# A change to a kernel

A Trainium2 kernel in raw Bass. Each change is traced through the code before it is run; then its result is given, and at the end why.

## The inputs

From the reference program:

~~~python
kernel_name = 'mk_gnn_resnorm_d4_gnn_r8_8fa63c'
~~~

The reference program's inputs, by name, type and shape:

~~~text
x: float32 [6250, 128]
src: int32 [106250]
dst: int32 [106250]
edge_attr_128: float32 [106250, 128]
edge_attr_16: float32 [106250, 16]
edge_attr_64: float32 [106250, 64]
L0_gnn_eps: float32 [4]
L0_gnn_W1: float32 [4, 128, 128]
L0_gnn_b1: float32 [4, 128]
L0_gnn_bn1_g: float32 [4, 128]
L0_gnn_bn1_b: float32 [4, 128]
L0_gnn_W2: float32 [4, 128, 128]
L0_gnn_b2: float32 [4, 128]
L0_gnn_bn2_g: float32 [4, 128]
L0_gnn_bn2_b: float32 [4, 128]
L0_gnn_obn_g: float32 [4, 128]
L0_gnn_obn_b: float32 [4, 128]
L0_gnn_ln_g: float32 [128]
L0_gnn_ln_b: float32 [128]
L0_gnn_fp_W1: float32 [128, 256]
L0_gnn_fp_b1: float32 [256]
L0_gnn_fp_ln1_g: float32 [256]
L0_gnn_fp_ln1_b: float32 [256]
L0_gnn_fp_W2: float32 [256, 128]
L0_gnn_fp_b2: float32 [128]
L0_gnn_fp_ln2_g: float32 [128]
L0_gnn_fp_ln2_b: float32 [128]
L1_gnn_W_S_w: float32 [128, 128]
L1_gnn_W_S_b: float32 [128]
L1_gnn_W_T_w: float32 [128, 128]
L1_gnn_W_T_b: float32 [128]
L1_gnn_T_w: float32 [128, 64]
L1_gnn_T_b: float32 [128]
L2_gnn_We: float32 [16, 128]
L2_gnn_be: float32 [128]
L2_gnn_W1: float32 [4, 128, 128]
L2_gnn_b1: float32 [4, 128]
L2_gnn_W2: float32 [4, 128, 128]
L2_gnn_b2: float32 [4, 128]
L2_gnn_gamma: float32 [4, 128]
L2_gnn_beta: float32 [4, 128]
L3_gnn_WQ: float32 [128, 128]
L3_gnn_WK: float32 [128, 128]
L3_gnn_WV: float32 [128, 128]
L3_gnn_WE: float32 [128, 128]
L3_gnn_bn_gamma: float32 [128]
L3_gnn_bn_beta: float32 [128]
~~~

## The kernel

This version passes the check below. Parts that the changes do not touch are left out, as marked.

~~~python
from contextlib import ExitStack
import numpy as np
import concourse.bass as bass
from concourse import mybir
F32, I32 = mybir.dt.float32, mybir.dt.int32
ALU, ACT = mybir.AluOpType, mybir.ActivationFunctionType
ds = bass.ds
N, E, D = 6250, 106250, 128
P = 128
LAYERS = 4
HEADS = 8
DH = D // HEADS
# ... lines 13 to 15 left out
TILES = -(-N // P)
BUCKETS = TILES + 1
NODES_PAD = BUCKETS * P
PER = 4
RING = 4
COLS = -(-E // (P * PER * RING)) * PER * RING
E_PAD = COLS * P
CHUNKS = (E + TILES * (P - 1)) // P + -(-(E_PAD - E) // P)
CHUNKS = -(-CHUNKS // (PER * RING)) * PER * RING
SLOTS = CHUNKS * P
LEAD = 3
LOOK = PER * RING
TCOLS = -(-CHUNKS // P)
GROUPS = CHUNKS // PER
TRIPS = GROUPS // RING
LOADS = COLS // PER // RING
TAIL = CHUNKS - COLS + PER
NT = 125
NTILES = N // NT
BLK = 2 * NT
NBLK = N // BLK
SLOTS_PS = 5
# ... lines 38 to 43 stand in the diff
    at, where = 0, {}
    for name, width in (("w1", LAYERS * D), ("w2", LAYERS * D), ("v1", LAYERS * D), ("v2", LAYERS * D),
                        ("f1", 2 * D), ("f2", 2 * D), ("ws", D), ("wt", D), ("we", D), ("kv", 2 * D), ("q", D)):
        where[name] = at
        at += width
    return where, at
def row_columns():
    at, where = 0, {}
    for name, width in (("ln_g", D), ("ln_b", D), ("f_b1", 2 * D), ("f_g1", 2 * D), ("f_h1", 2 * D),
                        ("f_b2", D), ("f_g2", D), ("f_h2", D), ("v_b2", LAYERS * D), ("gamma", LAYERS * D),
                        ("beta", LAYERS * D), ("eps", LAYERS)):
# ... lines 55 to 57 left out
def feature_columns():
    names = [f"{n}{l}" for n in ("b1", "bn1_g", "bn1_b", "b2", "bn2_g", "bn2_b", "obn_g", "obn_b", "v_b1")
             for l in range(LAYERS)] + ["s_b", "bn_g", "bn_b"]
    return {n: i for i, n in enumerate(names)}, len(names)
W_AT, W_N = weight_columns()
R_AT, R_N = row_columns()
# ... lines 64 to 107 left out
def rolled(eng, count, body):
    body(0, True)
    if count > 1:
        with eng.Fori(1, count) as i:
            body(i, False)
class Chain:
    def __init__(self, eng, sem):
        self.eng, self.sem, self.n, self.base, self.k = eng, sem, 0, None, 0
# ... lines 116 to 121 left out
    def wait(self):
        self.eng.wait_ge(self.sem, self.n if self.base is None else self.base + self.k)
    def link(self, ins):
        self.mark(ins)
        self.wait()
    def trip(self, i, per):
        self.base, self.k = self.n + i * per, 0
    def leave(self, trips, per):
        assert self.k == per, (self.k, per)
        self.n, self.base = self.n + trips * per, None
def program(nc, A):
    ctx = ExitStack()
    with ctx:
        def sb(name, shape, dt=F32):
            return ctx.enter_context(nc.sbuf_tensor(name, shape, dt))
        def sem(name):
            return ctx.enter_context(nc.semaphore(name))
        rec_d = nc.dram_tensor("rec_d", [SLOTS, REC_D], F32).ap()
        rec_s = nc.dram_tensor("rec_s", [SLOTS, REC_S], F32).ap()
        tile_row = {w: nc.dram_tensor(f"tile_row_{w}", [TCOLS, P], I32).ap() for w in "ds"}
        table = {"x": A["x"], "out": A["out"],
                 "xg": nc.dram_tensor("x_table", [N, D], F32).ap(),
                 "kv": nc.dram_tensor("kv_table", [N, 2 * D], F32).ap()}
        big = sb("big", [P, 5 * NODES_PAD])
        weights = sb("weights", [P, W_N])
        rows = sb("rows", [P, R_N])
        feats = sb("feats", [P, C_N])
        attr_w = sb("attr_w", [A64 + 2, D])
        ea_w = sb("ea_w", [A16 + 1, D])
        idx = {w: sb(f"idx_{w}", [P, CHUNKS + LOOK], I32) for w in "ds"}
        node = {w: sb(f"node_{w}", [P, CHUNKS + LOOK]) for w in "ds"}
        tile_at = sb("tile_at", [1, TCOLS * P], I32)
        packed = {w: sb(f"packed_{w}", [1, LEAD + TCOLS * P // PER], I32) for w in "ds"}
        last_chunk = {w: sb(f"last_chunk_{w}", [1, BUCKETS], I32) for w in "ds"}
        gath = sb("gath", [P, RING, PER, D])
        onehot = sb("onehot", [P, RING, PER, P])
        idx_ring = sb("idx_ring", [P, RING, PER], I32)
        q_ring = sb("q_ring", [P, RING, PER], I32)
# ... lines 160 to 165 stand in the diff
        mv = sb("mv", [P, NTILES * 3])
        mv3 = mv[:, :].rearrange("p (t s) -> p t s", s=3)
        scale = sb("scale", [P, NTILES])
        shift = sb("shift", [P, NTILES])
        eps1 = sb("eps1", [P, LAYERS])
        small_i = sb("small_i", [P, 2, BUCKETS], I32)
        ps = ctx.enter_context(nc.psum_tensor("ps", [P, 8, 512], F32))
        before = onehot[:, 0, 0, :]
        ones = onehot[:, 0, 1, :]
        small = onehot[:, 1, :, :].rearrange("p k e -> p (k e)")[:, 0:8 * BUCKETS]\
            .rearrange("p (a b) -> p a b", b=BUCKETS)
        small_pack, small_tile = (onehot[0:1, 2, k:k + 2, :].rearrange("p k e -> p (k e)")[:, 0:TCOLS * P // PER]
# ... lines 178 to 185 left out
        def row(name, width=D):
            name, l = name if isinstance(name, tuple) else (name, 0)
            at = R_AT[name] + l * D
            return rows[0:NT, at:at + width]
# ... lines 190 to 192 left out
        def part_of_big(shape, start=None):
            if start is not None:
                at[0] = start
            n = int(np.prod(shape[1:]))
            v = big[0:shape[0], at[0]:at[0] + n]
            at[0] += n
            assert at[0] <= 5 * NODES_PAD
            if len(shape) == 4:
                v = v.rearrange("p (a b c) -> p a b c", a=shape[1], b=shape[2])
            elif len(shape) == 3:
                v = v.rearrange("p (a b) -> p a b", a=shape[1])
            return v
        meta_d = part_of_big([P, COLS, 2], HT * NODES_PAD).bitcast(I32)
        pos_d = part_of_big([P, COLS]).bitcast(I32)
        key = {w: part_of_big([P, COLS]).bitcast(I32) for w in "ds"}
# ... lines 208 to 216 stand in the diff
        attr_t = part_of_big([P, RING, PER * P])
        a16_t = gath[0:A16 + 1, :, :, :].rearrange("p r k e -> p r (k e)")
        blank = part_of_big([P, REC_D], RE * NODES_PAD)
        blank_s = part_of_big([P, REC_S])
        meta_in = {"d": part_of_big([P, CHUNKS, 2], NA * NODES_PAD).bitcast(I32),
                   "s": part_of_big([P, CHUNKS, 2], HT * NODES_PAD).bitcast(I32)}
        attr_r = part_of_big([P, RING, PER, A64 + 2], RE * NODES_PAD)
        ea_r = part_of_big([P, RING, PER, D], HT * NODES_PAD)
        msg_r = part_of_big([P, RING, PER, D])
        kv_r = part_of_big([P, RING, PER, 2 * D], NA * NODES_PAD)
        eh_r = part_of_big([P, RING, PER, D])
        spare = sb("spare", [P, COLS * 3 + RING * PER * REC_S])
        meta_s = spare[:, 0:2 * COLS].rearrange("p (c m) -> p c m", m=2).bitcast(I32)
        pos_s = spare[:, 2 * COLS:3 * COLS].bitcast(I32)
        rec2 = spare[:, 3 * COLS:].rearrange("p (r k w) -> p r k w", r=RING, k=PER)
        sc_r = spare[:, 0:RING * PER * D].rearrange("p (r h d) -> p r h d", r=RING, d=DH)
# ... lines 233 to 238 stand in the diff
        dve_chain = sem("dve_chain")
        score_chain = sem("score_chain")
        totals_ready = sem("totals_ready")
        sums_ready = sem("sums_ready")
        tiles_ready = sem("tiles_ready")
        ranked = sem("ranked")
        moved = sem("moved")
        blank_s_done = sem("blank_s_done")
        blanked = sem("blanked")
        att_in = [sem(f"att_in{q}") for q in range(RING)]
        att2_in = [sem(f"att2_in{q}") for q in range(RING)]
        rec_mm, silu_done, rec_ready = sem("rec_mm"), sem("silu_done"), sem("rec_ready")
        rec2_ready = sem("rec2_ready")
        rec_out = [sem(f"rec_out{q}") for q in range(RING)]
        rec2_out = [sem(f"rec2_out{q}") for q in range(RING)]
# ... lines 254 to 259 stand in the diff
        gathered = {k: [sem(f"gathered_{k}{q}") for q in range(RING)] for k in ("sum", "attr", "msg", "attn")}
        turned, turned_in, q_rows = sem("turned"), sem("turned_in"), sem("q_rows")
        pads_zero = sem("pads_zero")
        hidden_full, hidden_free = sem("hidden_full"), sem("hidden_free")
        added = sem("added")
        ln_fifth = sem("ln_fifth")
        edge_in = {k: [sem(f"edge_in_{k}{q}") for q in range(RING)] for k in ("attr", "msg", "attn")}
# ... lines 267 to 274 left out
        def walk(eng, **mine):
            seen = {}
            stage = [0]
            def do(kind, *args):
                names = [kind, (kind, args[0])] if kind == "edges" else [kind]
# ... lines 280 to 309 left out
            return [[((x >> (6 * k)) & (63 * P)).with_bounds(min_val=0, max_val=NODES_PAD - P)
                     for k in range(PER)] for x in v]
        def onehots_before(n):
            return n["edges"] * (GROUPS + 1)
        src_of = {"sum": "d", "attr": "s", "msg": "d", "attn": "d"}
        @block.sync
        def _(sp):
# ... lines 317 to 327 stand in the diff
                sp.wait_ge(tiles_ready, k + 1)
                with nc.allow_non_contiguous_dma(reason="a few hundred values"):
                    sp.dma_start(tile_row[w].rearrange("k p -> p k"), small_i_tiles).then_inc(moved, 16)
                sp.wait_ge(moved, 32 * k + 16)
                sp.dma_start(tile_at[:, :], tile_row[w].rearrange("k p -> (k p)").unsqueeze(0)).then_inc(moved, 16)
                sp.wait_ge(moved, 32 * k + 32)
                r, b = (rec_d, blank) if w == "d" else (rec_s, blank_s)
                tail = (rd if w == "d" else rs)[:, CHUNKS - TAIL:CHUNKS, :]
                sp.dma_start(tail, b.unsqueeze(1).to_broadcast([P, TAIL, b.shape[1]])).then_inc(blanked, 16)
                with sp.Fori(0, BUCKETS) as i:
                    c = sp.value_load(last_chunk[w][0:1, ds(i, 1)], min_val=0, max_val=SLOTS - P)
                    sp.wait_ge(blanked, 16 * (BUCKETS + 1) * k + 16 * i + 16)
                    sp.dma_start(r[ds(c, P), :], b).then_inc(blanked, 16)
# ... lines 341 to 346 stand in the diff
                def trip(i, first):
                    for q in range(RING):
                        if not first:
                            sp.wait_ge(rec_ready, RING * i + q - RING + 1)
                        cols = ds((i * RING + q) * PER * P, PER * P)
                        sp.dma_start(attr_t[:, q, :], A["attr128_t"][:, cols]).then_inc(att_in[q], 16)
                        sp.dma_start(a16_t[:, q, :], A["attr16_t"][:, cols]).then_inc(att_in[q], 16)
                rolled(sp, LOADS, trip)
                for q in range(RING):
                    sp.wait_ge(rec_out[q], 16 * PER * LOADS)
                sp.wait_ge(ranked, 2)
                sp.nop(nofuse=True).then_inc(stage_done, 1)
            def load_attr64():
                a64 = A["attr64"].rearrange("(c p) w -> p c w", p=P)
                def trip(i, first):
                    for q in range(RING):
                        if not first:
                            sp.wait_ge(rec2_out[q], 16 * PER * i)
                        sp.dma_start(rec2[:, q, :, 0:A64], a64[:, ds((i * RING + q) * PER, PER), :])\
                          .then_inc(att2_in[q], 16)
                rolled(sp, LOADS, trip)
            def load_meta(n, w):
                if w == "d":
                    src = rd[:, :, 2 * D:REC_D]
                else:
                    for q in range(RING):
                        sp.wait_ge(rec2_out[q], 16 * PER * LOADS)
                    src = rs[:, :, A64 + 2:REC_S]
                sp.dma_start(meta_in[w], src.bitcast(I32)).then_inc(meta_loaded, 16)
            def edges(n, way, tab, l):
                if way == "sum":
                    if l == 0:
                        prepare("s")
                        sp.nop(nofuse=True).then_inc(blank_s_done, 1)
# ... lines 381 to 385 left out
                with sp.Fori(0, TRIPS) as i:
                    for q in range(RING):
                        sp.wait_ge(idx_ready, base + RING * i + q + 1)
# ... lines 389 to 391 left out
            sp.wait_ge(stage_done, total)
        @block.gpsimd
        def _(pool):
# ... lines 395 to 407 left out
            def scatter_d(n):
                def trip(i, first):
                    for q in range(RING):
                        pool.wait_ge(rec_ready, RING * i + q + 1)
                        pool.nop(nofuse=True)
                        for k in range(PER):
                            pool.indirect_dma_start(
                                rec_d, bass.IndirectOffsetOnAxis(ap=idx_ring[:, q, k:k + 1], axis=0),
                                rec[:, q, k, :], None).then_inc(rec_out[q], 16)
                rolled(pool, LOADS, trip)
            def scatter_s(start, trips):
                def trip(i, first):
                    for q in range(RING):
                        g = RING * i + q
                        if not first:
                            pool.wait_ge(rec2_out[q], 16 * PER * i)
                            pool.nop(nofuse=True)
                        pool.tensor_copy(rec2[:, q, :, A64 + 2:REC_S].bitcast(I32), meta_s[:, ds(g * PER, PER), :])
                        pool.tensor_copy(q_ring[:, q, :], pos_s[:, ds(g * PER, PER)]).then_inc(pool_step, 1)
                        pool.wait_ge(pool_step, 2 + g + 1)
                        pool.wait_ge(att2_in[q], 16 * (i + 1))
                        pool.nop(nofuse=True)
                        for k in range(PER):
                            pool.indirect_dma_start(
                                rec_s, bass.IndirectOffsetOnAxis(ap=q_ring[:, q, k:k + 1], axis=0),
                                rec2[:, q, k, :], None).then_inc(rec2_out[q], 16)
# ... lines 434 to 438 left out
            def edges(n, way, tab, l):
# ... lines 440 to 455 left out
        def _(pe):
# ... lines 457 to 461 left out
            def scatter_d(n):
                def trip(i, first):
                    for q in range(RING):
                        pe.wait_ge(att_in[q], 32 * i + 32)
                        if not first or q >= 2:
                            pe.wait_ge(rec_ready, RING * i + q - 1)
                        for k in range(PER):
                            c = slice(k * P, (k + 1) * P)
                            pe.matmul(ps[:, q % 2, c], attr_t[:, q, c], weight("we"), start=True, stop=True)
                            last = pe.matmul(ps[:, 2 + q % 2, c], a16_t[:, q, c], ea_w[:, :], start=True, stop=True)
                        last.then_inc(rec_mm, 1)
# ... lines 473 to 478 left out
            def edges_attn():
                def q_of(g, q, at_, base):
                    pe.wait_ge(onehot_ready, base + g + 1)
                    for k in range(PER):
                        last = pe.transpose(ps[:, 4 + q % 2, k * P:(k + 1) * P], onehot[:, q, k, :], ident[:, :])
                    last.then_inc(turned, 1)
                    pe.wait_ge(turned_in, g + 1)
                    for k in range(PER):
                        last = pe.matmul(ps[:, 6 + q % 2, k * P:(k + 1) * P], oht_r[:, q % 2, k, :],
                                         big[:, ds(at_[k] + RE * NODES_PAD, P)], start=True, stop=True)
                    last.then_inc(q_rows, 1)
                def sums(g, q):
                    pe.wait_ge(attn_ready, g + 1)
                    for k in range(PER):
# ... lines 493 to 496 left out
                        last = pe.matmul(ps[:, at2, c + P:c + 2 * P], gath[:, q, k, :], onehot[:, q, k, :],
                                         start=True, stop=True)
                    last.then_inc(seg_done, 1)
                return q_of, sums
            def edges(n, way, tab, l):
                base, done = onehots_before(n), n["edges", way]
                if way == "attn":
                    q_of, sums = edges_attn()
                    q_of(0, 0, tiles_of(mybir.EngineType.PE, "d", 0, 1)[0], base)
                    def trip(i, first):
                        at_ = tiles_of(mybir.EngineType.PE, "d", i * RING + 1, RING)
                        for q in range(RING):
                            q_of(i * RING + q + 1, (q + 1) % RING, at_[q], base)
                            if not (first and q == 0):
                                sums(i * RING + q - 1, (q - 1) % RING)
# ... lines 512 to 514 left out
                with pe.Fori(0, TRIPS) as i:
                    for q in range(RING):
                        pe.wait_ge(onehot_ready, base + RING * i + q + 1)
                        if way in ("sum", "attr"):
                            pe.wait_ge(gathered[way][q], 16 * PER * (done * TRIPS + i + 1))
                        if way == "attr":
                            pe.wait_ge(edge_in[way][q], 16 * (done * TRIPS + i + 1))
                        if way == "msg":
                            pe.wait_ge(msg_ready, done * GROUPS + RING * i + q + 1)
                        src = msg_r if way == "msg" else gath
                        for k in range(PER):
                            c = slice(k * P, (k + 1) * P)
                            last = pe.matmul(ps[:, q, c], src[:, q, k, :], onehot[:, q, k, :], start=True, stop=True)
                            if way == "attr":
                                last = pe.matmul(ps[0:A64 + 2, RING + q, c], attr_r[:, q, k, :], onehot[:, q, k, :],
                                                 start=True, stop=True)
                        last.then_inc(seg_done, 1)
            def blocks(n, one, fixed=False, ready=None):
                base = n["blocks"] * NBLK
                def sweep(i, first):
                    for s in range(SLOTS_PS):
# ... lines 536 to 539 left out
                        one(i * SLOTS_PS + s, s).then_inc(mm_full, 1)
# ... lines 541 to 545 left out
            def linear(n, terms, func, bias, dst, g, b):
                def one(j, s):
                    for t, (w, src) in enumerate(terms):
                        k = P if w != "attr" else A64 + 2
                        lhs = attr_w[:, :] if w == "attr" else weight(w[0], w[1] * D)
                        last = pe.matmul(ps[:, s, 0:BLK], lhs, T(src, rows_=k)[:, ds(j * BLK, BLK)],
# ... lines 552 to 554 left out
            def to_nat(n, src, dst):
                def one(j, s):
                    for k in range(2):
                        last = pe.transpose(ps[0:NT, s, k * D:(k + 1) * D], T(src)[:, j * BLK + k * NT:j * BLK + (k + 1) * NT],
# ... lines 559 to 561 left out
            def to_t(n, src, w, off, dst):
                def one(j, s):
                    for k in range(2):
                        last = pe.transpose(ps[:, s, k * NT:(k + 1) * NT],
# ... lines 566 to 569 left out
            def linear_nat(n, terms, w, bias, dst):
                def one(j, s):
                    for k in range(2):
                        for t, (src, name, off) in enumerate(terms):
                            last = pe.matmul(ps[0:NT, s, k * w:(k + 1) * w], T(src)[:, j * BLK + k * NT:j * BLK + (k + 1) * NT],
# ... lines 575 to 577 left out
            def norm_linear(n, src, mid, w, bias, g, b):
                def one(j, s):
                    return pe.matmul(ps[:, s, 0:BLK], weight(w[0], w[1] * D), T(mid)[:, ds(j * BLK, BLK)],
                                     start=True, stop=True)
                blocks(n, one, ready=lambda j: pe.wait_ge(act_blk, n["applied"] * NBLK + j + 1))
            def norm_out(n, src, dst, func, tab):
                def one(j, s):
                    for k in range(2):
                        last = pe.transpose(ps[0:NT, s, k * D:(k + 1) * D],
                                            T(XT)[:, j * BLK + k * NT:j * BLK + (k + 1) * NT], ident[:, :])
                    return last
                blocks(n, one, fixed=True, ready=lambda j: pe.wait_ge(added, n["norm_out"] * NBLK + j + 1))
            def layer_norm(n, b, w, g, h, relu, to, tab, have):
# ... lines 591 to 598 left out
                def one(j, s):
                    for k in range(2):
                        at_ = b * NODES_PAD + (2 * j + k) * w
                        last = pe.transpose(ps[:, s, k * NT:(k + 1) * NT], big[0:NT, at_:at_ + D], ident[0:NT, 0:NT])
                    return last
                blocks(n, one, fixed=True, ready=ready)
            def conv(n, l):
# ... lines 606 to 610 left out
                def one(j, s):
# ... lines 612 to 614 left out
                    for k in range(2):
                        last = pe.matmul(ps[0:NT, s, k * D:(k + 1) * D],
# ... lines 617 to 621 left out
            def q_tiles(n, src, dst):
                pe.wait_ge(pads_zero, 1)
                def one(j, s):
                    for k in range(2):
                        c = (2 * j + k) * P
                        last = pe.matmul(ps[:, s, k * P:(k + 1) * P], T(src, NODES_PAD)[:, c:c + P], weight("q"),
# ... lines 628 to 634 left out
        def _(act):
            def scatter_d(n):
                def trip(i, first):
                    for q in range(RING):
                        g = RING * i + q
                        act.wait_ge(rec_mm, g + 1)
                        if not first:
                            act.wait_ge(rec_out[q], 16 * PER * i)
                        act.activation(rec[:, q, :, 0:D], ps[:, q % 2, :].rearrange("p (k f) -> p k f", f=D), ACT.Copy)
                        act.activation(rec[:, q, :, D:2 * D], ps[:, 2 + q % 2, :].rearrange("p (k f) -> p k f", f=D),
                                       ACT.Silu)
                        act.copy(rec[:, q, :, 2 * D:REC_D].bitcast(I32), meta_d[:, ds(g * PER, PER), :])
                        act.copy(idx_ring[:, q, :], pos_d[:, ds(g * PER, PER)]).then_inc(rec_ready, 1)
                rolled(act, LOADS, trip)
            def edges(n, way, tab, l):
                done = n["edges", way]
                if way == "msg":
                    with act.Fori(0, TRIPS) as i:
                        for q in range(RING):
                            act.wait_ge(msg_sum, done * GROUPS + RING * i + q + 1)
                            act.activation(msg_r[:, q, :, :], msg_r[:, q, :, :], ACT.Relu).then_inc(msg_ready, 1)
                if way == "attn":
                    def turn(g, q):
# ... lines 658 to 671 stand in the diff
            def attend(n):
                root(n, mv[:, 1:2])
            def evacuate(n, one, end):
                base = n["blocks"] * NBLK
                with act.Fori(0, SWEEPS) as i:
                    for s in range(SLOTS_PS):
                        act.wait_ge(mm_full, base + SLOTS_PS * i + s + 1)
                        one(i * SLOTS_PS + s, s).then_inc(mm_free, 1)
                if end:
                    act.wait_ge(mm_free, base + NBLK)
                    act.nop(nofuse=True).then_inc(stage_done, 1)
            def linear(n, terms, func, bias, dst, g, b):
                base = n["blocks"] * NBLK
                evacuate(n, lambda j, s: act.activation(T(dst)[:, ds(j * BLK, BLK)], ps[:, s, 0:BLK], func,
                                                        bias=feat(bias)), g is None)
                if g is not None:
                    root(n, mv[:, 1:2])
            def to_nat(n, src, dst):
                evacuate(n, lambda j, s: act.activation(
                    big[0:NT, ds(dst * NODES_PAD + j * 2 * D, 2 * D)], ps[0:NT, s, 0:2 * D], ACT.Copy), True)
            def to_t(n, src, w, off, dst):
                evacuate(n, lambda j, s: act.activation(T(dst)[:, ds(j * BLK, BLK)], ps[:, s, 0:BLK], ACT.Copy), True)
            def apply(dst, src, func, j):
                act.activation(T(dst)[:, ds(j * BLK, BLK)], T(src)[:, ds(j * BLK, BLK)], func,
                               bias=shift[:, 0:1], scale=scale[:, 0:1]).then_inc(act_blk, 1)
# ... lines 697 to 704 left out
            FIFTH = NTILES // 5
# ... lines 706 to 709 left out
            def end_of(n, tab):
                if tab is not None:
                    act.wait_ge(fifth_stored, 16 * 5 * (n["io_fifths"] + 1))
                act.nop(nofuse=True).then_inc(stage_done, 1)
# ... lines 714 to 732 left out
            def layer_norm(n, b, w, g, h, relu, to, tab, have):
# ... lines 734 to 748 left out
                def fifth(i, first):
                    for k in range(FIFTH):
                        t = big[0:NT, ds(b * NODES_PAD + k * w + i * (FIFTH * w), w)]
                        last = act.activation(t, t, ACT.Identity, bias=shift[0:NT, ds(i * FIFTH + k, 1)],
                                              scale=scale[0:NT, ds(i * FIFTH + k, 1)])
                    last.then_inc(ln_part, 1)
# ... lines 755 to 762 left out
            def conv(n, l):
                for j in range(NBLK):
                    act.wait_ge(hidden_full, n["conv"] * NBLK + j + 1)
                    act.activation(T(HT)[:, j * BLK:(j + 1) * BLK], hid(j), ACT.Silu,
                                   bias=feat(f"v_b1{l}")).then_inc(hidden_free, 1)
            def q_tiles(n, src, dst):
                evacuate(n, lambda j, s: act.activation(T(dst, NODES_PAD)[:, ds(j * 2 * P, 2 * P)],
                                                        ps[:, s, 0:2 * P], ACT.Copy), True)
            def store(n, b, tab, w):
                act.dma_start(table[tab].rearrange("(t p) w -> p t w", p=NT), nat(b, w)).then_inc(io_done, 16)
                act.wait_ge(io_done, 16 * (n["io"] + 1))
                act.nop(nofuse=True).then_inc(stage_done, 1)
            def load_x(n, b):
                act.dma_start(nat(b), A["x"].rearrange("(t p) w -> p t w", p=NT)).then_inc(io_done, 16)
                act.wait_ge(io_done, 16 * (n["io"] + 1))
                act.nop(nofuse=True).then_inc(stage_done, 1)
            walk(act, scatter_d=scatter_d, edges=edges, linear=linear, to_nat=to_nat, to_t=to_t,
                 norm_apply=norm_apply, norm_linear=norm_linear, norm_out=norm_out, layer_norm=layer_norm,
                 attend=attend, conv=conv, q_tiles=q_tiles, store=store, load_x=load_x)
        @block.vector
# ... lines 783 to 798 stand in the diff
                    last = dve.memset(node[w][:, CHUNKS:], -1.0)
                last.then_inc(stage_done, 1)
            def rank(n, w):
                k = "ds".index(w)
                meta = meta_d if w == "d" else meta_s
                ch.link(dve.tensor_single_scalar(tile_i, key[w], 7, ALU.arith_shift_right))
# ... lines 805 to 815 stand in the diff
                ch.link(dve.tensor_copy(small_i[:, 0, :], small[:, 1, :]))
                ch.link(dve.tensor_single_scalar(small_i[:, 1, :], small_i[:, 0, :], 7, ALU.arith_shift_right))
                ch.link(dve.tensor_copy(small[:, 2, :], small_i[:, 1, :]))
                ch.link(dve.tensor_tensor_scan(small[:, 3, :], ones[:, 0:BUCKETS], small[:, 2, :], 0.0,
                                               ALU.mult, ALU.add))
                ch.link(dve.tensor_tensor(small[:, 4, :], small[:, 3, :], small[:, 2, :], ALU.subtract))
                ch.link(dve.scalar_tensor_tensor(small[:, 5, :], small[:, 4, :], float(P), ps[:, 7, 0:BUCKETS],
                                                 ALU.mult, ALU.add))
                ch.link(dve.tensor_scalar(small[:, 5, :], small[:, 5, :], -1.0, None, ALU.add))
                ch.link(dve.tensor_scalar(small[:, 6, :], small[:, 3, :], -1.0, 0.0, ALU.add, ALU.max))
                dve.tensor_scalar(last_chunk[w][:, :], small[0:1, 6, :], float(P), None, ALU.mult)
                for c in range(TCOLS):
                    ch.link(dve.tensor_scalar(small[:, 7, c:c + 1], part[:, :], float(c * P), None, ALU.add))
                    ch.link(dve.tensor_scalar(small[:, 1, :], small[:, 4, :], small[:, 7, c:c + 1], 0.0, ALU.is_le,
# ... lines 830 to 845 stand in the diff
                acc = small_pack
                ch.link(dve.tensor_copy(acc, four[:, :, PER - 1]))
                for k in reversed(range(PER - 1)):
                    ch.link(dve.tensor_copy(small_tile, four[:, :, k]))
                    ch.link(dve.scalar_tensor_tensor(acc, acc, 64.0, small_tile, ALU.mult, ALU.add))
                dve.tensor_copy(packed[w][:, LEAD:], acc)
                dve.wait_ge(meta_loaded, 16 * ("ds".index(w) + 1))
                dve.tensor_copy(idx[w][:, 0:CHUNKS], meta_in[w][:, :, 0])
                dve.tensor_copy(node[w][:, 0:CHUNKS], meta_in[w][:, :, 1]).then_inc(stage_done, 1)
            def edges(n, way, tab, l):
                w, done = src_of[way], n["edges", way]
                for q in range(RING):
                    dve.tensor_copy(idx_ring[:, q, :], idx[w][:, q * PER:(q + 1) * PER]).then_inc(idx_ready, 1)
                if way == "sum":
                    dve.tensor_scalar(T(AC), T(XT), eps1[:, l:l + 1], None, ALU.mult)
# ... lines 861 to 865 left out
                ch.link(dve.memset(T(AC, NODES_PAD)[:, N:], 0.0))
# ... lines 867 to 871 left out
                def add(g, q, at_, between=()):
                    dve.wait_ge(seg_done, n["edges"] * GROUPS + g + 1)
                    if way in ("sum", "attr"):
                        free(g, q)
                    for k in range(PER):
                        c = slice(k * P, (k + 1) * P)
                        ch.wait()
# ... lines 879 to 893 left out
                def one_hots(g, q):
                    dve.tensor_tensor(onehot[:, q, :, :], iota[:, :].unsqueeze(1).to_broadcast([P, PER, P]),
                                      node[w][:, ds(g * PER, PER)].unsqueeze(2).to_broadcast([P, PER, P]),
                                      ALU.is_equal).then_inc(onehot_ready, 1)
                def message(i, q):
                    dve.wait_ge(gathered[way][q], 16 * PER * (done * TRIPS + i + 1))
                    dve.wait_ge(edge_in[way][q], 16 * (done * TRIPS + i + 1))
                    dve.tensor_tensor(msg_r[:, q, :, :], gath[:, q, :, :], ea_r[:, q, :, :], ALU.add)\
                       .then_inc(msg_sum, 1)
                def times_q(i, q):
                    dve.wait_ge(gathered[way][q], 16 * PER * (i + 1))
                    dve.wait_ge(q_rows, i * RING + q + 1)
                    sch.mark(dve.tensor_tensor(gath[:, q, :, :], kv_r[:, q, :, 0:D],
                                               ps[:, 6 + q % 2, :].rearrange("p (k f) -> p k f", f=D), ALU.mult))
                def times_eh(i, q):
                    dve.wait_ge(edge_in[way][q], 16 * (i + 1))
                    sch.wait()
                    sch.mark(dve.tensor_tensor(gath[:, q, :, :], gath[:, q, :, :], eh_r[:, q, :, :], ALU.mult))
                def head_sums(q):
                    sch.wait()
                    sch.mark(dve.tensor_reduce(heads[:, q, :], gath[:, q, :, :].rearrange("p k (h d) -> p (k h) d", d=DH),
                                               mybir.AxisListType.X, ALU.add))
                def clamp(q):
                    sch.wait()
                    dve.tensor_scalar(heads[:, q, :], heads[:, q, :], -5.0 * DH ** 0.5, 5.0 * DH ** 0.5,
                                      ALU.max, ALU.min).then_inc(score_ready, 1)
                def times_scores(g, q):
                    ch.wait()
                    dve.wait_ge(exp_done, g + 1)
                    sc = sc_r[:, q, :, :].rearrange("p (k h) d -> p k (h d)", k=PER)
                    dve.tensor_tensor(gath[:, q, :, :], kv_r[:, q, :, D:2 * D], sc, ALU.mult).then_inc(attn_ready, 1)
                def free_read(g, q):
                    if way == "attn":
                        dve.wait_ge(attn_ready, g + 1)
# ... lines 928 to 934 stand in the diff
                        sch.trip(i, 3 * RING)
                    if not first:
                        ch.k -= lag * adds
                    at_ = tiles_of(mybir.EngineType.DVE, w, i * RING - lag, RING)
# ... lines 939 to 946 stand in the diff
                            if not (first and q == 0):
                                steps.append(lambda: free_read(g - 1, before_q))
                        elif way == "msg":
                            steps = [lambda: one_hots(g + 1, (q + 1) % RING), lambda: message(i, q), lambda: None,
                                     lambda: free_read(g, q)]
                        else:
                            steps = [lambda: one_hots(g + 1, (q + 1) % RING)]
                        if first and q < lag:
                            for step in steps:
                                step()
                        else:
                            add(g - lag, (q - lag) % RING, at_[q], steps)
                rolled(dve, TRIPS, trip)
                ch.k += lag * adds
                ch.leave(TRIPS, RING * adds)
                ch.n -= lag * adds
                at_ = tiles_of(mybir.EngineType.DVE, w, GROUPS - lag, lag)
                last = lambda: None
                if way == "attn":
                    sch.leave(TRIPS, 3 * RING)
                    last = lambda: times_scores(GROUPS - 1, RING - 1)
# ... lines 968 to 971 left out
                ch.wait()
                dve.nop(nofuse=True).then_inc(stage_done, 1)
            def bn_finish(n, g, b):
                ch.link(dve.bn_aggr(mv[:, 0:2], stats[:, 0:NBLK * 6]))
                dve.tensor_scalar(mv[:, 1:2], mv[:, 1:2], EPS, None, ALU.add).then_inc(var_ready, 1)
# ... lines 977 to 981 left out
            def linear(n, terms, func, bias, dst, g, b):
# ... lines 983 to 990 left out
                ch.wait()
                bn_finish(n, g, b)
            def norm_apply(n, src, dst, func, then):
# ... lines 994 to 998 left out
                ch.wait()
                bn_finish(n, *then)
            def norm_linear(n, src, mid, w, bias, g, b):
                base = n["blocks"] * NBLK
                with dve.Fori(0, SWEEPS) as i:
                    ch.trip(i, SLOTS_PS)
                    for s in range(SLOTS_PS):
                        d = T(src)[:, ds(s * BLK + i * (SLOTS_PS * BLK), BLK)]
                        dve.wait_ge(mm_full, base + SLOTS_PS * i + s + 1)
                        dve.tensor_scalar(d, ps[:, s, 0:BLK], feat(bias), None, ALU.add).then_inc(mm_free, 1)
# ... lines 1009 to 1011 left out
                ch.wait()
                bn_finish(n, g, b)
            def norm_out(n, src, dst, func, tab):
                with dve.Fori(0, NBLK) as j:
                    dve.wait_ge(act_blk, n["applied"] * NBLK + j + 1)
                    x = T(XT)[:, ds(j * BLK, BLK)]
                    dve.tensor_tensor(x, x, T(dst)[:, ds(j * BLK, BLK)], ALU.add).then_inc(added, 1)
            def q_tiles(n, src, dst):
                dve.memset(T(src, NODES_PAD)[:, N:], 0.0).then_inc(pads_zero, 1)
            def conv(n, l):
# ... lines 1022 to 1037 left out
                ch.wait()
                dve.nop(nofuse=True).then_inc(stage_done, 1)
            def linear_nat(n, terms, w, bias, dst):
                base = n["blocks"] * NBLK
                with dve.Fori(0, SWEEPS) as i:
                    for s in range(SLOTS_PS):
# ... lines 1044 to 1048 left out
                        else:
                            ins = dve.tensor_tensor(d.rearrange("p (t w) -> p t w", w=w),
# ... lines 1051 to 1054 left out
                dve.nop(nofuse=True).then_inc(stage_done, 1)
            def layer_norm(n, b, w, g, h, relu, to, tab, have):
                if not have:
# ... lines 1058 to 1063 left out
                    ch.wait()
# ... lines 1065 to 1072 left out
                dve.tensor_scalar(sq, sq, EPS, None, ALU.add).then_inc(var_ready, 1)
# ... lines 1074 to 1078 left out
                for i in range(5):
# ... lines 1080 to 1084 left out
                    last = dve.tensor_tensor(x, x, row(h, w).unsqueeze(1).to_broadcast([NT, k, w]), ALU.add)
                    if relu:
                        ch.link(last)
                        last = dve.tensor_scalar(x, x, 0.0, None, ALU.max)
                    last.then_inc(ln_fifth, 1)
                if to is None and tab is None:
                    if g is not None:
                        dve.wait_ge(ln_fifth, 5 * n["scaled"] + 5)
                    dve.nop(nofuse=True).then_inc(stage_done, 1)
            def add_(n, a, b):
                dve.tensor_tensor(nat(a), nat(a), nat(b), ALU.add).then_inc(stage_done, 1)
            def copy(n, a, b):
                dve.tensor_copy(nat(a), nat(b)).then_inc(stage_done, 1)
            def attend(n):
# ... lines 1099 to 1107 left out
                ch.wait()
                bn_finish(n, "bn_g", "bn_b")
            walk(dve, setup=setup, rank=rank, scatter_d=scatter_d, load_meta=load_meta,
                 edges=edges, linear=linear, norm_apply=norm_apply, norm_linear=norm_linear, norm_out=norm_out,
                 linear_nat=linear_nat, layer_norm=layer_norm, add=add_, copy=copy, attend=attend, conv=conv,
                 q_tiles=q_tiles)
def kernel(**inputs):
# ... lines 1115 to 1129 left out
    src, dst = g["src"], g["dst"]
    if src.dtype != np.int32:
        src, dst = src.astype(np.int32), dst.astype(np.int32)
# ... lines 1133 to 1157 left out
    A = {k: nc.dram_tensor(f"in_{k}", v.shape, mybir.dt.from_np(v.dtype), kind="ExternalInput").ap()
         for k, v in arrays.items()}
    A["out"] = nc.dram_tensor("out", (N, D), F32, kind="ExternalOutput").ap()
# ... lines 1161 to 1163 left out
~~~

## The check

Each version is built for the chip and then run in the instruction-level simulator with its race detector on. The run must end, and the outputs must be finite and agree with the reference within bounds. A version can fail by a data race, a semaphore race, a deadlock, NaN or inf, wrong values, a read of memory that it has not written, or a refusal by the build. The simulator fills memory that was never written with NaN and refuses most reads of bytes that still belong to an earlier tile.

## Change 1, to the kernel above

~~~diff
--- before.py
+++ after.py
@@ -38,6 +38,7 @@
 SWEEPS = NBLK // SLOTS_PS
 REC_D = D + D + 2
 REC_S = A64 + 2 + 2
+STEP = 10
 PARTS = (8, 8, 8)
 XT, HT, AC, NA, RE = range(5)
 def weight_columns():
@@ -160,6 +161,7 @@
         heads = sb("heads", [P, RING, PER * HEADS])
         iota = sb("iota", [P, P])
         part = sb("part", [P, 1])
+        one = sb("one", [P, 1])
         ident = sb("ident", [P, P])
         stats = sb("stats", [P, NTILES * 6])
         st3 = stats[0:NT, :].rearrange("p (t s) -> p t s", s=6)
@@ -208,9 +210,8 @@
         val = {w: part_of_big([P, COLS]).bitcast(I32) for w in "ds"}
         tile_i = part_of_big([P, COLS]).bitcast(I32)
         tile_f = part_of_big([P, COLS])
-        equal = part_of_big([P, COLS])
-        count = part_of_big([P, COLS])
-        match = part_of_big([P, COLS])
+        equal = [part_of_big([P, COLS]) for _ in range(2)]
+        count = [part_of_big([P, COLS]) for _ in range(2)]
         pos_f = part_of_big([P, COLS])
         ones_c = part_of_big([P, COLS])
         rec = part_of_big([P, RING, PER, REC_D])
@@ -233,6 +234,7 @@
         oht_r = spare[:, RING * PER * D:RING * PER * D + 2 * PER * P].rearrange("p (r k e) -> p r k e", r=2, k=PER)
         pos = {"d": pos_d, "s": pos_s}
         stage_done = sem("stage_done")
+        keys_in = sem("keys_in")
         loaded = sem("loaded")
         consts = sem("consts")
         pool_step = sem("pool_step")
@@ -254,6 +256,7 @@
         meta_loaded = sem("meta_loaded")
         idx_ready = sem("idx_ready")
         onehot_ready = sem("onehot_ready")
+        distances = sem("distances")
         msg_sum, msg_ready = sem("msg_sum"), sem("msg_ready")
         attn_ready, score_ready, exp_done = sem("attn_ready"), sem("score_ready"), sem("exp_done")
         seg_done = sem("seg_done")
@@ -317,11 +320,13 @@
             rd = rec_d.rearrange("(c p) w -> p c w", p=P)
             rs = rec_s.rearrange("(c p) w -> p c w", p=P)
             def setup(n):
+                for w, name in (("d", "dst"), ("s", "src")):
+                    sp.dma_start(key[w], A[f"{name}_key"]).then_inc(keys_in, 16)
+                for w, name in (("d", "src"), ("s", "dst")):
+                    sp.dma_start(val[w], A[f"{name}_val"]).then_inc(keys_in, 16)
                 for dst, src in ((T(XT), A["x_t"]), (weights[:, :], A["weights"]), (feats[:, :], A["feats"]),
                                  (rows[:, :], A["rows"].partition_broadcast(P)),
-                                 (attr_w[:, :], A["attr_w"]), (ea_w[:, :], A["ea_w"]),
-                                 (key["d"], A["dst_key"]), (key["s"], A["src_key"]),
-                                 (val["d"], A["src_val"]), (val["s"], A["dst_val"])):
+                                 (attr_w[:, :], A["attr_w"]), (ea_w[:, :], A["ea_w"])):
                     sp.dma_start(dst, src).then_inc(loaded, 16)
             def prepare(w):
                 k = "ds".index(w)
@@ -341,6 +346,7 @@
                 sp.wait_ge(blanked, 16 * (BUCKETS + 1) * (k + 1))
             def rank(n, w):
                 prepare(w)
+                sp.wait_ge(loaded, 16 * 6)
                 sp.wait_ge(ranked, 1)
                 sp.nop(nofuse=True).then_inc(stage_done, 1)
             def scatter_d(n):
@@ -658,14 +664,28 @@
                         act.wait_ge(turned, g + 1)
                         act.activation(oht_r[:, q % 2, :, :], ps[:, 4 + q % 2, :].rearrange("p (k e) -> p k e", e=P),
                                        ACT.Copy).then_inc(turned_in, 1)
+                    def one_hots(g, q, wait):
+                        if wait:
+                            act.wait_ge(seg_done, n["edges"] * GROUPS + g - RING + 1)
+                        for k in range(PER):
+                            last = act.activation(onehot[:, q, k, :], iota[:, :], ACT.Abs, scale=-1.0,
+                                                  bias=node["d"][:, ds(g * PER + k, 1)])
+                        last.then_inc(distances, 1)
+                        act.wait_ge(distances, g + 1)
+                        act.activation(onehot[:, q, :, :], onehot[:, q, :, :], ACT.Relu, bias=one[:, 0:1], scale=-1.0)\
+                           .then_inc(onehot_ready, 1)
+                    one_hots(0, 0, False)
+                    one_hots(1, 1, False)
                     turn(0, 0)
-                    with act.Fori(0, TRIPS) as i:
+                    def trip(i, first):
                         for q in range(RING):
+                            one_hots(i * RING + q + 2, (q + 2) % RING, not (first and q < 2))
                             turn(i * RING + q + 1, q + 1)
                             act.wait_ge(score_ready, RING * i + q + 1)
                             act.activation(sc_r[:, q, :, :], heads[:, q, :].unsqueeze(2)
                                            .to_broadcast([P, PER * HEADS, DH]), ACT.Exp, scale=1.0 / DH ** 0.5)\
                                .then_inc(exp_done, 1)
+                    rolled(act, TRIPS, trip)
             def root(n, v):
                 act.wait_ge(var_ready, n["norms"] + 1)
                 act.activation(v, v, ACT.Sqrt).then_inc(std_ready, 1)
@@ -783,16 +803,15 @@
         def _(dve):
             ch, sch = Chain(dve, dve_chain), Chain(dve, score_chain)
             def setup(n):
-                dve.wait_ge(loaded, 16 * 10)
+                dve.wait_ge(keys_in, 16 * 4)
                 dve.wait_ge(consts, 5)
                 ch.mark(dve.memset(blank, 0.0))
                 ch.link(dve.memset(blank_s, 0.0))
                 dve.memset(blank[:, REC_D - 1:REC_D].bitcast(I32), P)
                 dve.memset(blank_s[:, REC_S - 1:REC_S].bitcast(I32), P)
                 dve.memset(ones_c, 1.0)
+                dve.memset(one[:, :], 1.0)
                 dve.memset(rec2[:, :, :, A64:A64 + 2], 1.0)
-                eps = rows[:, R_AT["eps"]:R_AT["eps"] + LAYERS]
-                dve.tensor_scalar(eps1[:, :], eps, 1.0, None, ALU.add)
                 for w in "ds":
                     dve.memset(idx[w][:, CHUNKS:], 0)
                     dve.memset(packed[w][:, 0:LEAD], 0)
@@ -805,11 +824,13 @@
                 ch.link(dve.tensor_copy(tile_f, tile_i))
                 dve.tensor_single_scalar(meta[:, :, meta.shape[2] - 1], key[w], P - 1, ALU.bitwise_and)
                 dve.tensor_copy(meta[:, :, 0], val[w])
-                with dve.Fori(0, BUCKETS) as b:
-                    ch.trip(b, 1)
-                    ch.link(dve.tensor_scalar(equal, tile_f, iota[:, ds(b, 1)], 0.0, ALU.is_equal, ALU.add,
-                                              accum_out=small[:, 0, ds(b, 1)]))
-                ch.leave(BUCKETS, 1)
+                with dve.Fori(0, BUCKETS // STEP) as i:
+                    ch.trip(i, STEP)
+                    for m in range(STEP):
+                        b = i * STEP + m
+                        ch.link(dve.tensor_scalar(equal[m % 2], tile_f, iota[:, ds(b, 1)], 0.0, ALU.is_equal, ALU.add,
+                                                  accum_out=small[:, 0, ds(b, 1)]))
+                ch.leave(BUCKETS // STEP, STEP)
                 dve.memset(pos_f, 0.0).then_inc(totals_ready, 1)
                 dve.wait_ge(sums_ready, k + 1)
                 ch.link(dve.tensor_scalar(small[:, 1, :], ps[:, 6, 0:BUCKETS], float(P - 1), None, ALU.add))
@@ -830,16 +851,18 @@
                                               ALU.add, accum_out=small[:, 2, c:c + 1]))
                 ch.link(dve.tensor_scalar(small[:, 7, 0:TCOLS], small[:, 2, 0:TCOLS], -1.0, float(P), ALU.add, ALU.mult))
                 dve.tensor_copy(small_i_tiles, small[:, 7, 0:TCOLS]).then_inc(tiles_ready, 1)
-                for_b = 4
-                with dve.Fori(0, BUCKETS) as b:
-                    ch.trip(b, for_b)
-                    ch.link(dve.tensor_scalar(equal, tile_f, iota[:, ds(b, 1)], None, ALU.is_equal))
-                    ch.link(dve.tensor_tensor_scan(count, ones_c, equal, small[:, 5, ds(b, 1)], ALU.mult, ALU.add))
-                    ch.link(dve.tensor_tensor(match, equal, count, ALU.mult))
-                    ch.link(dve.tensor_tensor(pos_f, pos_f, match, ALU.add))
-                ch.leave(BUCKETS, for_b)
+                with dve.Fori(0, BUCKETS // STEP) as i:
+                    ch.trip(i, 3 * STEP)
+                    for m in range(STEP):
+                        b, e, c = i * STEP + m, equal[m % 2], count[m % 2]
+                        ch.link(dve.tensor_scalar(e, tile_f, iota[:, ds(b, 1)], None, ALU.is_equal))
+                        ch.link(dve.tensor_tensor_scan(c, ones_c, e, small[:, 5, ds(b, 1)], ALU.mult, ALU.add))
+                        dve.nop(nofuse=True)
+                        ch.link(dve.copy_predicated(pos_f, e.bitcast(I32), c))
+                ch.leave(BUCKETS // STEP, 3 * STEP)
                 dve.tensor_copy(pos[w], pos_f).then_inc(ranked, 1)
             def scatter_d(n):
+                dve.tensor_scalar(eps1[:, :], rows[:, R_AT["eps"]:R_AT["eps"] + LAYERS], 1.0, None, ALU.add)
                 rank(n, "s")
             def load_meta(n, w):
                 four = tile_at[:, :].rearrange("p (g k) -> p g k", k=PER)
@@ -928,7 +951,8 @@
                     else:
                         dve.wait_ge(msg_sum, done * GROUPS + g + 1)
                     free(g, q)
-                one_hots(0, 0)
+                if way != "attn":
+                    one_hots(0, 0)
                 def trip(i, first):
                     ch.trip(i, RING * adds)
                     if way == "attn":
@@ -939,8 +963,8 @@
                     for q in range(RING):
                         g, before_q = i * RING + q, (q - 1) % RING
                         if way == "attn":
-                            steps = [lambda: one_hots(g + 1, (q + 1) % RING), lambda: times_q(i, q),
-                                     lambda: times_eh(i, q), lambda: head_sums(q)]
+                            steps = [lambda: times_q(i, q), lambda: times_eh(i, q), lambda: None,
+                                     lambda: head_sums(q)]
                             if not (first and q == 0):
                                 steps.append(lambda: times_scores(g - 1, before_q))
                             steps.append(lambda: clamp(q))
~~~

### Trace

1. Hunks, in diff order.
- `STEP = 10`.
- `one`, SBUF [P,1].
- `equal` and `count` become pairs and `match` goes, which moves `pos_f`, `ones_c`, `rec` and `attr_t` in `big`.
- New semaphores `keys_in` and `distances`.
- SP setup: four key/value DMAs on `keys_in` come first, then six on `loaded`.
- SP rank: wait `loaded` 96.
- ACT attn: one-hots built by Abs and Relu, loop through `rolled`.
- DVE setup: wait `keys_in` 64, memset `one`, `eps1` removed.
- DVE rank: both bucket loops unrolled by 10, `copy_predicated` into `pos_f`.
- DVE scatter_d: `eps1` computed there.
- DVE edges: attn builds no one-hots; step list altered.

2. Constants. TILES=49, BUCKETS=50, NODES_PAD=6400, COLS=832, CHUNKS=880, GROUPS=220, TRIPS=55. 50//10=5 exactly, so buckets 0..49 are all visited.

3. Does the `big` layout collide? From 6400: meta_d to 8064, pos_d 8896, keys 10560, vals 12224, tile_i 13056, tile_f 13888, equal pair 15552, count pair 17216, pos_f 18048, ones_c 18880, rec (4·4·258=4128) 23008, attr_t (2048) 25056. `blank` starts at 25600. There are 544 columns left, and XT stays below 6400. `meta_in["d"]` (19200..20960) overlaps only rec, as before the shift, and SP waits for every `rec_out` before ending scatter_d. AC (12800..19200) is written in edges "sum", after rank "s" has finished: SP also waits for `ranked` 2 before ending scatter_d; rec's overlap [18880,19200) is drained by the same `rec_out` waits. No new live overlap.

4. SBUF total. big 128000; weights 3328·4=13312; rows 2948·4=11792; feats 156; attr_w and ea_w 1024; idx and node 14336; tile_at 3584; packed 1816; last_chunk 400; gath and onehot 16384; rings 128; heads 512; iota and ident 1024; stats 1200; mv 600; scale and shift 400; eps1 and part 20; small_i 400; spare with A64=64 (its name suggests it; the definition is left out) 14336. The sum is about 209424 against about 212,800. `one` is 4 bytes, so a build that fitted still fits unless it was nearly full.

5. Loads. `keys_in` receives 4·16=64 and DVE waits for 64, the full count, so all four landed. `loaded` receives 96 and SP waits for 96 before its rank `stage_done`. Who reads the six tensors before then? Printed readers are PE scatter_d (`weight("we")`, `ea_w`) and the moved `eps1`, both one stage after rank. DVE setup no longer touches `rows`. The walk's own stage wait is left out; the kernel's structure of `stage_done` totals depends on it. No printed wait for `loaded` 160 survives.

6. `eps1`. Written first in DVE scatter_d, then rank("s") issues dozens of `ch.link` waits on later DVE instructions, so it has completed long before `T(AC)` reads it in "sum". The same-engine stale scalar the Trainium skill's "VectorE: DVE Perf Modes" warns of needs no intervening wait; here there are many.

7. First bucket loop. trip 0: base=n, k 1..10; trip 4: base n+40, k to 10. `leave` asserts k==10 and adds 50, the same total as before. Accumulator columns are 0..49.

8. Second loop. Three links per bucket (compare, scan, copy_predicated), 30 per trip, `leave(5, 30)` agrees. Every link waits for its own instruction, so `e` and `c` are complete at the predicated copy. The nop adds no increment.

9. Values. `e` is 1.0 or 0.0; bitcast gives 0x3F800000 or 0, a true integer mask. Old: pos_f += e·c, once per element. New: pos_f = c where e holds. Each element has one tile number, so the results agree; unmatched ones stay 0 from the memset. All operands are SBUF, [P,832], starting at partition 0, so neither the quadrant refusal nor the hang applies. The printed argument order (out, mask, data) is natural; the Trainium skill does not give the builder's signature.

10. ACT one-hot values. Abs(-iota+node)=|node-e|; Relu(1-that) is 1 at equality, 0 otherwise for integers. node=-1 gives at least 1 and node=128 gives at least 1, both 0. Largest group is 221, whose columns 884..887 lie inside 896 and hold -1. `one` is memset by DVE before setup's `stage_done`. Inner `def one` functions are local to PE routines and `evacuate`'s parameter is local, so ACT edges sees the tensor. ACT.Abs is filler in `exp_and_others`, the table set that also holds Exp.

11. ACT read-after-write: the last Abs of group g raises `distances` to g+1, and the wait is for g+1, so the in-place Relu reads finished data. attn runs once, as its `16 * PER * (i + 1)` gather waits already assume.

12. Slot reuse. one_hots(g) overwrites slot g%4, last read by transpose(g-4) and sums(g-4). Wait: `seg_done` ≥ edges·220+g-3, which is sums(g-4) complete; PE matmuls complete in order, so the transpose is covered too. g=0..3 have no earlier reader in this stage. g=4 waits for 1; g=221 waits for 218. Sound.

13. Deadlock? ACT step g waits for sums(g-2). PE issues it after q_of(g), needing one-hot g (ACT step g-2) and turn(g) (ACT step g-1), both earlier. It also needs `attn_ready` of g-2: DVE step g-1 after exp(g-2), ACT step g-2, and q_rows of g-1, already available. First case: ACT step 2 needs sums(0), PE step 1, with turn(2) from ACT step 1. Last: step 219 builds 221 and turns 220, and PE transposes 220. No cycle appears.

14. DVE steps. The attn list keeps four entries before the optional one, so the interleaving length is unchanged. times_q, times_eh and head_sums keep their order and marks, three per group, matching `3 * RING`.

15. `onehot_ready` count. ACT adds 2+220=222, while `onehots_before` counts 221 per call. Would a later edges call start one too high? Base at attn itself is right, since earlier calls each add 221. The surplus matters only if another edges stage follows. The stage list is left out; every table of ways lists attn last and attn runs once, so on printed evidence nothing follows.

16. Weighing. No certain fault was found. The riskiest new access is ACT overwriting the onehot ring, closed by `act.wait_ge(seg_done, n["edges"] * GROUPS + g - RING + 1)`. Remaining doubts are the surplus increment and the signature of `copy_predicated`. The forecast is a pass.

Verdict before the run: it passes the check (chance of passing: 82 in 100).

### Result

The version passed the check.

## Why change 1 passed

A near version deadlocked:

~~~text
DeadlockException: Deadlock detected!
simulate(): machine quiescent with 17 timeline(s) still parked — deadlock:
  core 0 I-11638: parked on SemWait { wait: SyncWait { sync_type: semaphore, id: 108, ant_name: Some("sums_ready"), wait_mode: sem_ge_imm, wait_value: Some(10), wait_reg: None }, receive_overhead_ns: 7 }
  core 0 I-2241: parked on SemWait { wait: SyncWait { sync_type: semaphore, id: 100, ant_name: Some("stage_done"), wait_mode: sem_ge_imm, wait_value: Some(2), wait_reg: None }, receive_overhead_ns: 12 }
[cut]
~~~

From that version to this one:

~~~diff
--- before.py
+++ after.py
@@ -827,7 +827,7 @@
                 with dve.Fori(0, BUCKETS // STEP) as i:
                     ch.trip(i, STEP)
-                    for k in range(STEP):
-                        b = i * STEP + k
-                        ch.link(dve.tensor_scalar(equal[k % 2], tile_f, iota[:, ds(b, 1)], 0.0, ALU.is_equal, ALU.add,
+                    for m in range(STEP):
+                        b = i * STEP + m
+                        ch.link(dve.tensor_scalar(equal[m % 2], tile_f, iota[:, ds(b, 1)], 0.0, ALU.is_equal, ALU.add,
                                                   accum_out=small[:, 0, ds(b, 1)]))
                 ch.leave(BUCKETS // STEP, STEP)
@@ -854,8 +854,9 @@
                 with dve.Fori(0, BUCKETS // STEP) as i:
                     ch.trip(i, 3 * STEP)
-                    for k in range(STEP):
-                        b, e, c = i * STEP + k, equal[k % 2], count[k % 2]
+                    for m in range(STEP):
+                        b, e, c = i * STEP + m, equal[m % 2], count[m % 2]
                         ch.link(dve.tensor_scalar(e, tile_f, iota[:, ds(b, 1)], None, ALU.is_equal))
                         ch.link(dve.tensor_tensor_scan(c, ones_c, e, small[:, 5, ds(b, 1)], ALU.mult, ALU.add))
+                        dve.nop(nofuse=True)
                         ch.link(dve.copy_predicated(pos_f, e.bitcast(I32), c))
                 ch.leave(BUCKETS // STEP, 3 * STEP)
~~~

The easiest break is a Python name in DVE `rank`. It sets `k = "ds".index(w)`, so k is 0 or 1, and after the first bucket loop it reads it again in `dve.wait_ge(sums_ready, k + 1)`. The new unrolled loop sits between those two lines. Here it is `for m in range(STEP):`, so k survives and the wait asks for 1 or 2.

The near version wrote `for k in range(STEP):`. A Python loop variable outlives its loop, so k was 9 at the wait. The message shows exactly that value: `sums_ready` parked with `wait_value: Some(10)`. The producer lines are left out, but at the first rank such a count is not reached. The park on `stage_done` at 2 is likely an engine waiting for the rank stage to end.

The rule comes from the code and Python scoping, confirmed by the message. The passing kernel before the change was safe because its bucket loops were `dve.Fori(0, BUCKETS) as b` with no inner Python loop over k. The second loop's rename has no printed later read of k to protect. The added `dve.nop(nofuse=True)` is not explained by this message.

The trace in hindsight. The forecast was right, but its reasons leave out the place where the near version failed. Steps 7 and 8 count the chain increments correctly (10 and 30 per trip, five trips), yet neither follows k from `"ds".index(w)` across the new loop to `sums_ready, k + 1`. Step 10 checks shadowing only for `one`.

The `big` offsets, the 209424-byte sum, the `seg_done` targets 1 and 218, and 222 against 221 one-hots all recount.

Steps 5 and 15 rest on the left-out stage list, and step 4 guesses A64. The pass settles for the simulator that `copy_predicated` accepts this argument order, that the space fits, and that the surplus increment does no damage in this program.

To carry over. When a hardware loop body is unrolled with a Python `for`, check whether the new loop variable already names something in that function that is read after the loop, above all in a semaphore wait value.
